# A change to a kernel

A Trainium2 kernel in raw Bass. Each change is traced through the code before it is run; then its result is given, and at the end why.

## The inputs

From the reference program:

~~~python
kernel_name = 'mk_prb_d1_jaxref_r4_aa847f'
_drawn_inputs = setup_inputs
def setup_inputs(seed: int=0):
    np.random.seed(seed)
    _w = jnp.asarray
    def _L0_attn_setup():
        import jax, jax.numpy as jnp
        import numpy as np
        import math
        THETA = 500.0
        SCALE = 1.0
        NUM_HEADS = 16
        def apply_rope(t, theta=THETA, scale=SCALE):
            D = t.shape[-1]
            L = t.shape[-2]
            half = D // 2
            freqs = 1.0 / theta ** (jnp.arange(half, dtype=jnp.float32) / half)
            angles = scale * jnp.arange(L, dtype=jnp.float32)[:, None] * freqs[None, :]
            cos = jnp.cos(angles)
            sin = jnp.sin(angles)
            t1, t2 = (t[..., :half], t[..., half:])
            return jnp.concatenate([t1 * cos - t2 * sin, t1 * sin + t2 * cos], axis=-1)
        key = jax.random.key(seed)
        k1, k2, k3 = jax.random.split(key, 3)
        B, L, Dm = (2, 1024, 256)
        x = jax.random.normal(k1, (B, L, Dm), dtype=jnp.float32)
        w_qkv = jax.random.normal(k2, (Dm, 3 * Dm), dtype=jnp.float32) * (1.0 / math.sqrt(Dm))
        b_qkv = jnp.zeros((3 * Dm,), dtype=jnp.float32)
        w_out = jax.random.normal(k3, (Dm, Dm), dtype=jnp.float32) * (1.0 / math.sqrt(Dm))
        b_out = jnp.zeros((Dm,), dtype=jnp.float32)
        return {'x': x, 'w_qkv': w_qkv, 'b_qkv': b_qkv, 'w_out': w_out, 'b_out': b_out}
    _L0_attn_in = _L0_attn_setup()
    def _L0_ffn_setup():
        import jax, jax.numpy as jnp
        import numpy as np
        B, S, D, T = (4, 1024, 256, 8)
        key = jax.random.key(seed)
        k1, k2, k3, k4 = jax.random.split(key, 4)
        x = jax.random.normal(k1, (B, S, D), dtype=jnp.float32)
        tile_sigs = jax.random.normal(k2, (T, D), dtype=jnp.float32)
        bound = 1.0 / np.sqrt(D)
        W = jax.random.uniform(k3, (T, D, D), minval=-bound, maxval=bound, dtype=jnp.float32)
        b = jax.random.uniform(k4, (T, D), minval=-bound, maxval=bound, dtype=jnp.float32)
        return {'x': x, 'tile_sigs': tile_sigs, 'W': W, 'b': b}
    _L0_ffn_in = _L0_ffn_setup()
    _d = {'L0_attn_x': _L0_attn_in['x'], 'L0_attn_w_qkv': _L0_attn_in['w_qkv'], 'L0_attn_b_qkv': _L0_attn_in['b_qkv'], 'L0_attn_w_out': _L0_attn_in['w_out'], 'L0_attn_b_out': _L0_attn_in['b_out'], 'L0_ffn_tile_sigs': _L0_ffn_in['tile_sigs'], 'L0_ffn_W': _L0_ffn_in['W'], 'L0_ffn_b': _L0_ffn_in['b']}
    _x0 = _d['L0_attn_x']
    _d['L0_attn_x'] = jax.random.normal(jax.random.fold_in(jax.random.key(seed), 1), (2, 2048, 256), dtype=_x0.dtype)
    del _x0
    return _d
def setup_inputs(seed=0):
    import zlib
    import numpy as np
    out = dict(_drawn_inputs(seed))
    spreads = {'L0_attn_b_qkv': (0.0, 0.1), 'L0_attn_b_out': (0.0, 0.1)}
    factors = {}
    for name, (base, spread) in spreads.items():
        noise = np.random.default_rng([zlib.crc32(name.encode()), seed]).standard_normal(out[name].shape)
        drawn = base * np.exp(spread * noise) if base else spread * noise
        out[name] = jnp.asarray(drawn.astype(out[name].dtype))
    for name, factor in factors.items():
        out[name] = (out[name] * factor).astype(out[name].dtype)
    return out
~~~

## The kernel

This version passes the check below. Parts that the changes do not touch are left out, as marked.

~~~python
from contextlib import ExitStack
import numpy as np
import concourse.bass as bass
from concourse import mybir
ALU = mybir.AluOpType
ACT = mybir.ActivationFunctionType
F32 = mybir.dt.float32
BF16 = mybir.dt.bfloat16
I32 = mybir.dt.int32
AX_X = mybir.AxisListType.X
P = 128
B, L, D = 2, 2048, 256
H = 16
DH = D // H
T = 8
THETA = 500.0
EPS = 1e-5
TOKENS = B * L
TILES = TOKENS // P
KD = D // P
GROUP = 512
GT = GROUP // P
GROUPS = L // GROUP
MB = 2 * KD
PARTS = 3
SLOTS = B * H
KT = L // P
QC = L // 512
HEAD_BUFS = 4
WIDE = 3
LEAD = 5
P_BUFS = 3
RS = 6 * DH
PAIRS = ((0, 0), (0, 1), (0, 2), (1, 0), (1, 1), (2, 0))
RA = RS + PARTS
LOG_P = P.bit_length() - 1
VW = 32
NT = TILES + T
FFN_TILES = (2, 2, 1, 1)
BODY_TILES = sum(FFN_TILES)
def build_tables():
    half = DH // 2
# ... lines 43 to 46 left out
    rope = np.stack([np.tile(np.concatenate([cos, cos]), (heads, 1)), np.tile(np.concatenate([-sin, sin]), (heads, 1))]).astype(np.float32)
# ... lines 48 to 58 left out
    before = (p < p.T).astype(np.float32)
    upto = np.tril(np.ones((T, T), np.float32)).reshape(1, -1).repeat(P, 0)
    tile_row = (P * np.arange(NT, dtype=np.float32))[None, :].repeat(P, 0)
# ... lines 62 to 64 left out
def routed_attention_kernel(nc, x, w_qkv, b_qkv, w_out, b_out, sigs_t, ffn_w, ffn_b,
                            bqk_cols, rope, ident, swap, pick, rank, dispatch, token_id, out):
    parts_dram = nc.dram_tensor("qk_parts", (PARTS, 2 * D, TOKENS), BF16, kind="Internal").ap()
    xn_dram = nc.dram_tensor("xn", (TOKENS, D), F32, kind="Internal").ap()
    id_dram = nc.dram_tensor("token_of_row", (NT * P, 1), I32, kind="Internal").ap()
    y_dram = nc.dram_tensor("ffn_sorted", (NT * P, D), F32, kind="Internal").ap()
    with ExitStack() as top:
        def keep(name, shape, dt=F32):
            return top.enter_context(nc.sbuf_tensor(name, shape, dt))
        v_sb = keep("v_sb", [P, TILES, D])
# ... lines 75 to 80 stand in the diff
        wout_sb = keep("wout_sb", [P, KD, D])
        bout_row = keep("bout_row", [P, D])
        dispatch_sb = keep("dispatch_sb", [P, P + T * T + NT + 1])
        id_sb = keep("id_sb", [P, TILES], I32)
# ... lines 85 to 95 stand in the diff
        sp.dma_start(q_st[r * DH:(r + 1) * DH, :], parts_dram[qa, bass.ds(row, DH), cols]).then_inc(signal, 16)
# ... lines 97 to 103 stand in the diff
    DRAIN = 4
    VN = D + T
    with ExitStack() as ctx:
        def sb(name, shape, dt=F32):
            return ctx.enter_context(nc.sbuf_tensor(name, shape, dt))
        def sem(name):
            return ctx.enter_context(nc.semaphore(name))
# ... lines 111 to 116 left out
        cos_sb = sb("cos_sb", [P, TOKENS])
        sin_sb = sb("sin_sb", [P, TOKENS])
# ... lines 119 to 139 left out
        rest = [sb(f"rest{i}", [P, GROUP]) for i in range(4)]
        parts = [sb(f"parts{i}", [P, PARTS, MB, GROUP], BF16) for i in range(2)]
        xt_ps = [ctx.enter_context(nc.psum_tensor(f"xt_ps{k}", [P, GROUP], F32)) for k in range(KD)]
        qk_ps = [ctx.enter_context(nc.psum_tensor(f"qk_ps{k}", [P, GROUP], F32)) for k in range(2)]
        sw_ps = [ctx.enter_context(nc.psum_tensor(f"sw_ps{k}", [P, GROUP], F32)) for k in range(2)]
        v_ps = [ctx.enter_context(nc.psum_tensor(f"v_ps{k}", [P, 512], F32)) for k in range(2)]
        norm_in = sem("norm_in")
        weights_in = sem("weights_in")
# ... lines 148 to 153 stand in the diff
        stats_done = sem("stats_done")
        moments_done = sem("moments_done")
        std_done = sem("std_done")
        rstd_done = sem("rstd_done")
# ... lines 158 to 164 stand in the diff
        v_done = sem("v_done")
        gate_step = sem("gate_step")
# ... lines 167 to 169 left out
        qsin_done = sem("qsin_done")
        roped_done = sem("roped_done")
# ... lines 172 to 179 stand in the diff
        def exists(i, s):
# ... lines 181 to 186 stand in the diff
            return i * 2 + s // MB
        def bodies(engine, step):
            for s in range(BODY):
                step(0, s)
            with engine.Fori(1, BODIES - 1) as i:
                for s in range(BODY):
                    step(i, s)
            for s in range(BODY + DRAIN):
# ... lines 195 to 198 left out
        def _(sp):
            def const(to, of, signal):
                sp.dma_start(to, of).then_inc(signal, 16)
            def load_x(i, s):
                G, g = group(i, s), s // MB % 2
                if later(G, 2):
                    sp.wait_ge(xn_done, G - 1)
                sp.dma_start(x_sb[g][:], rows(x_view, G)).then_inc(x_in[g], 16)
            def step(i, s):
                if s % MB or not exists(i, s):
                    return
# ... lines 210 to 231 stand in the diff
                sp.wait_ge(parts_out[g], 16 * PARTS * BODIES)
        @block.scalar
        def _(act):
            act.dma_start(bqk_raw[:], bqk_cols).then_inc(small_in, 16)
            act.dma_start(sig_sb[:], sigs_t.rearrange("(k p) t -> p k t", p=P)).then_inc(small_in, 16)
            act.dma_start(wvs_sb[:, :, 0:D], w_qkv[:, 2 * D:3 * D].rearrange("(k p) n -> p k n", p=P)).then_inc(small_in, 16)
# ... lines 238 to 244 stand in the diff
                nc.scalar.activation(std[:], moments[:, :, 1], ACT.Sqrt, bias=eps_col[:]).then_inc(std_done, 1)
            def copy_xt(i, s):
                G, g = group(i, s), s // MB % 2
# ... lines 248 to 250 left out
                for k in range(KD):
                    last = nc.scalar.copy(xt_sb[g][:, k, :], xt_ps[k][:])
                last.then_inc(xt_done, 1)
# ... lines 254 to 270 left out
            def step(i, s):
# ... lines 272 to 277 left out
                if s % MB == 1 and group_exists(i, s + MB):
                    std_dev(i, s + MB)
                if s % MB == 3 and group_exists(i, s + MB):
                    copy_xt(i, s + MB)
# ... lines 282 to 284 left out
            bodies(act, step)
        @block.gpsimd
# ... lines 287 to 292 stand in the diff
            pool.dma_start(wout_sb[:], w_out.rearrange("(k p) n -> p k n", p=P)).then_inc(late_in, 16)
            pool.dma_start(pick_sb[:], pick).then_inc(late_in, 16)
            pool.dma_start(bout_row[:], b_out.partition_broadcast(P)).then_inc(late_in, 16)
            pool.dma_start(dispatch_sb[:], dispatch).then_inc(late_in, 16)
            pool.dma_start(id_sb[:], token_id).then_inc(late_in, 16)
# ... lines 298 to 303 stand in the diff
                pool.wait_ge(roped_done, n + 1)
                pool.sem_inc(qk_seen, 1)
                nc.gpsimd.tensor_tensor(qcos[s % 2][:], qk_sb[s % 2][:], cos_sb[:, bass.ds(G * GROUP, GROUP)],
                                        ALU.mult).then_inc(qcos_done, 1)
            def less_hi(i, s):
                n, g, m = i * BODY + s, s // MB % 2, s % MB
                pool.wait_ge(hi_done, n + 1)
                pool.wait_ge(lo_done, n + 1)
                nc.gpsimd.tensor_tensor(rest[s % 4][:], roped[s % 2][:], parts[g][:, 0, m, :],
                                        ALU.subtract).then_inc(rest_done, 1)
            def step(i, s):
# ... lines 315 to 320 left out
        def _(dve):
# ... lines 322 to 327 left out
            def norm(i, s):
                G, g = group(i, s), s // MB % 2
                dve.wait_ge(x_in[g], (i + s // BODY) * 16 + 16)
                for t in range(GT):
                    last = nc.vector.bn_stats(stats[:, t, :], x_sb[g][:, t, :])
# ... lines 333 to 338 left out
            def norm_rest(i, s):
# ... lines 340 to 346 left out
                for t in range(GT):
                    last = nc.vector.tensor_scalar(xn_sb[g][:, t, :], x_sb[g][:, t, :], moments[:, t, 0:1],
# ... lines 349 to 356 left out
            def route(i, s):
                G = group(i, s)
                dve.wait_ge(v_done, (G + 1) * GT + 2)
                nc.vector.tensor_reduce(gmax[:], gate[:], AX_X, ALU.max).then_inc(gate_step, 1)
                dve.wait_ge(gate_step, G * 4 + 1)
                for t in range(GT):
                    last = nc.vector.scalar_tensor_tensor(ranked[:, t, :], gate[:, t, :], gmax[:, t:t + 1], rank_row[:],
                                                          ALU.is_equal, ALU.mult)
                last.then_inc(gate_step, 1)
                dve.wait_ge(gate_step, G * 4 + 2)
                nc.vector.tensor_reduce(first[:], ranked[:], AX_X, ALU.max).then_inc(gate_step, 1)
                dve.wait_ge(gate_step, G * 4 + 3)
                for t in range(GT):
                    last = nc.vector.tensor_scalar(onehot[:, bass.ds(G * GT + t, 1), :].rearrange("p a e -> p (a e)"),
                                                   rank_row[:], first[:, t:t + 1], None, ALU.is_equal)
# ... lines 372 to 377 stand in the diff
                dve.wait_ge(roped_done, n + 1)
                nc.vector.tensor_tensor(qsin[s % 2][:], sw_ps[s % 2][:], sin_sb[:, bass.ds(G * GROUP, GROUP)],
                                        ALU.mult).then_inc(qsin_done, 1)
# ... lines 381 to 383 left out
                nc.vector.tensor_tensor(roped[s % 2][:], qcos[s % 2][:], qsin[s % 2][:], ALU.add).then_inc(roped_done, 1)
            def lo_part(i, s):
                n, g, m = i * BODY + s, s // MB % 2, s % MB
                dve.wait_ge(rest_done, n + 3)
                dve.wait_ge(mid_done, n + 1)
                nc.vector.tensor_tensor(parts[g][:, 2, m, :], rest[s % 4][:], parts[g][:, 1, m, :],
                                        ALU.subtract).then_inc(lo_done, 1)
            def step(i, s):
# ... lines 392 to 404 left out
            dve.wait_ge(small_in, 16 * 6)
            nc.vector.tensor_scalar(spos[:], sig_sb[:], 0.0, None, ALU.is_gt).then_inc(signs_done, 1)
            nc.vector.tensor_scalar(sneg[:], sig_sb[:], 0.0, None, ALU.is_lt).then_inc(signs_done, 1)
            nc.vector.tensor_copy(bqk[:, 0:KD], bqk_raw[:, 0:KD]).then_inc(consts_done, 1)
            nc.vector.tensor_scalar(bqk[:, KD:MB], bqk_raw[:, KD:MB], float(DH) ** -0.5, None, ALU.mult).then_inc(consts_done, 1)
            dve.wait_ge(signs_done, 2)
            nc.vector.tensor_tensor(wvs_sb[:, :, D:VN], spos[:], sneg[:], ALU.subtract).then_inc(signs_done, 1)
            dve.wait_ge(norm_in, 16)
# ... lines 413 to 418 stand in the diff
            def transposes(i, s):
                G, g = group(i, s), s // MB % 2
# ... lines 421 to 423 left out
                for k in range(KD):
                    for t in range(GT):
                        last = nc.tensor.transpose(xt_ps[k][:, t * P:(t + 1) * P], xn_sb[g][:, t, k * P:(k + 1) * P],
                                                   ident_sb[:])
                last.then_inc(xt_mm, 1)
            def project(i, s):
# ... lines 430 to 432 left out
                if exists(i, s - 2):
                    pe.wait_ge(qk_done, i * BODY + s - 1)
                for k in range(KD):
                    last = nc.tensor.matmul(qk_ps[s % 2][:], wqk_sb[:, k, m * P:(m + 1) * P], xt_sb[g][:, k, :],
                                            start=(k == 0), stop=(k == KD - 1))
# ... lines 438 to 443 stand in the diff
                                            start=(k == 0), stop=(k == KD - 1))
                last.then_inc(v_mm, 1)
            def swap_halves(i, s):
                pe.wait_ge(qk_done, i * BODY + s + 1)
                pe.wait_ge(qsin_done, i * BODY + s + 1)
                nc.tensor.matmul(sw_ps[s % 2][:], swap_sb[:], qk_sb[s % 2][:], start=True, stop=True).then_inc(swap_mm, 1)
            def step(i, s):
                if exists(i, s):
                    project(i, s)
                if s % MB == MB - 1 and group_exists(i, s + MB):
                    transposes(i, s + MB)
                if exists(i, s - 1):
                    project_v(i, s - 1)
                    swap_halves(i, s - 1)
# ... lines 458 to 468 stand in the diff
    FETCHES = 3
    FFN_TURN_AT = (3, 7)
    FFN_AT = (5, 9)
    O_AT = 2
# ... lines 473 to 479 stand in the diff
        def psum(name, shape):
# ... lines 481 to 495 stand in the diff
        upto_rows = sb("upto_rows", [P, T, T])
        end_row = sb("end_row", [P, T])
        start_row = sb("start_row", [P, T])
        place = sb("place", [P, TILES, T])
        place_own = sb("place_own", [P, TILES, T])
        place_sum = sb("place_sum", [P, TILES])
        row_of = sb("row_of", [P, TILES], I32)
        past = sb("past", [P, NT, T])
        past_count = sb("past_count", [P, NT])
        expert = sb("expert", [P, NT])
        tile_of = sb("tile_of", [P, TILES], I32)
        id_place_part = sb("id_place_part", [P, TILES])
        id_place = sb("id_place", [P, TILES], I32)
        token_of = sb("token_of", [P, NT], I32)
        tile_idx = sb("tile_idx", [P, NT, 2], I32)
        no_ids = sb("no_ids", [P, NT], I32)
# ... lines 512 to 518 stand in the diff
        rden = sb("rden", [P, KT])
        st_ps = [psum(f"st_ps{i}", [P, L // 2]) for i in range(2)]
# ... lines 521 to 528 stand in the diff
        exp_done = sem("exp_done")
# ... lines 530 to 534 left out
        wide_read = sem("wide_read")
# ... lines 536 to 542 stand in the diff
        ids_zero_out = sem("ids_zero_out")
# ... lines 544 to 562 left out
        def known(slot, n):
            return isinstance(slot, int) and slot == n
# ... lines 565 to 592 left out
        def _(sp):
# ... lines 594 to 597 left out
            def store_ffn(m, c):
                t = m * BODY_TILES + c
                sp.wait_ge(ffn_done, t + 1 + BODY_TILES)
                rows = y_dram[t * P:(t + 1) * P, :] if isinstance(m, int) else y_view[bass.ds(t, 1)].rearrange("n p d -> (n p) d")
                sp.dma_start(rows, y_tile[c % 2][:]).then_inc(y_stored[c % 2], 16)
# ... lines 603 to 607 left out
                            store_ffn(stores, c)
# ... lines 609 to 614 stand in the diff
            sp.dma_start(token_of[:], id_dram.rearrange("(p n) a -> p (n a)", p=P)).then_inc(ids_in, 16)
            load_body(0, 1, None)
            with sp.Fori(2, H // HEAD_BUFS) as j:
                load_body(0, j, j - 2)
            with sp.Fori(0, H // HEAD_BUFS) as j:
                load_body(1, j, j + (H // HEAD_BUFS - 2))
            m = NT // BODY_TILES
            for c in range(NT % BODY_TILES):
                store_ffn(m, c)
            for c in range(2):
# ... lines 625 to 637 stand in the diff
                nc.gpsimd.tensor_copy(vh[u][:, :, 0:DH], v_sb[:, b * KT:(b + 1) * KT, bass.ds(h * DH, DH)]).then_inc(vh_done, 1)
            def fetch(m, c):
# ... lines 640 to 642 left out
                nc.gpsimd.tensor_copy(idx[c][:, 1:3], tile_idx[:, bass.ds(t, 1), :].rearrange("p a n -> p (a n)")).then_inc(idx_done, 1)
# ... lines 644 to 672 left out
        def _(act):
# ... lines 674 to 678 left out
            def slot_work(slot, i, u):
                for kt in range(KT):
                    if kt >= P_BUFS:
                        act.wait_ge(pv_mm, slot * KT + kt - P_BUFS + 1)
                    for half in range(2):
                        act.wait_ge(st_mm, slot * 2 * KT + 2 * kt + half + 1)
                        nc.scalar.activation(probs[kt % P_BUFS][:, half * (L // 2):(half + 1) * (L // 2)], st_ps[half][:],
                                             ACT.Exp).then_inc(exp_done, 1)
                    if kt == TURN_AT + 1 and not known(slot, SLOTS - 1):
# ... lines 688 to 690 left out
            load_shift(0, 0)
# ... lines 692 to 703 stand in the diff
                nc.vector.tensor_reduce(maxima[:, qt, j:j + 1], wide_ps[k % WIDE][:], AX_X, ALU.max).then_inc(wide_read, 1)
            def shift_chain(step, slot, maxima, last_read):
                part = [shift[:, a * KT:(a + 1) * KT] for a in range(PARTS)]
                if step == 0:
                    dve.wait_ge(wide_read, last_read)
                    ins = nc.vector.tensor_reduce(neg_max[:], maxima[:], AX_X, ALU.max, negate=True)
                else:
                    dve.wait_ge(shift_step, slot * 6 + step)
                    if step == 1:
                        ins = nc.vector.tensor_copy(part[0], neg_max[:])
                    elif step == 2:
                        ins = nc.vector.tensor_tensor(shift_rest[:, 0, :], neg_max[:], part[0], ALU.subtract)
                    elif step == 3:
                        ins = nc.vector.tensor_copy(part[1], shift_rest[:, 0, :])
                    elif step == 4:
                        ins = nc.vector.tensor_tensor(shift_rest[:, 1, :], shift_rest[:, 0, :], part[1], ALU.subtract)
                    else:
                        ins = nc.vector.tensor_copy(part[2], shift_rest[:, 1, :])
# ... lines 722 to 729 left out
            def take_o(slot, use, k):
# ... lines 731 to 734 left out
                nc.vector.tensor_tensor(o_sb[:].rearrange("p (q c) n -> p c q n", c=KT // QC)[:, :, :, bass.ds(slot * DH, DH)],
                                        turned[:, :, 0:DH].rearrange("p (c q) d -> p c q d", q=QC),
                                        rden[:].rearrange("p (c q) -> p c q", q=QC).unsqueeze(3).broadcast_to([P, KT // QC, QC, DH]),
                                        ALU.mult).then_inc(wide_read, 1)
# ... lines 739 to 741 left out
            def take_ffn(t, m, use, k, c):
                dve.wait_ge(wide_mm, use)
                dve.wait_ge(y_stored[c % 2], (m * (BODY_TILES // 2) + c // 2) * 16 + 16)
# ... lines 745 to 783 stand in the diff
                last_read = None
                for kt in range(KT):
                    ahead, qt = target(kt)
                    for j in range(QC):
# ... lines 788 to 793 stand in the diff
                    if kt == KT - LEAD - 1:
                        last_read = first + k
                    if kt == O_AT and not known(slot, 0):
                        take_o(slot - 1, first + k + 1, k)
                        k += 1
                    for n, c in enumerate(ffn):
                        if kt == FFN_TURN_AT[n]:
                            take_turned(first + k + 1, k, c)
                            k += 1
                        if kt == FFN_AT[n]:
                            take_ffn((i - 1) * BODY_TILES + c, i - 1, first + k + 1, k, c)
                            k += 1
# ... lines 806 to 817 stand in the diff
                if qt == KT:
                    take_shift(0, k + 1, k)
                    k += 1
            bodies(dve, slot_work)
# ... lines 822 to 833 stand in the diff
                    q0 = half * (L // 2) + c * 512
                    last = nc.tensor.matmul(st_ps[half][:, c * 512:(c + 1) * 512], k_st[u][0:RA, kt * P:(kt + 1) * P],
                                            q_st[u][0:RA, q0:q0 + 512], start=True, stop=True)
                last.then_inc(st_mm, 1)
            def values(slot, u, kt):
                if kt == 0:
                    if not known(slot, 0):
                        pe.wait_ge(o_read, slot)
                    pe.wait_ge(vh_done, slot + 1)
                pe.wait_ge(exp_done, slot * 2 * KT + 2 * kt + 2)
                for c in range(QC):
                    last = nc.tensor.matmul(o_ps[VW * c:VW * (c + 1), :], vh[u][:, kt, :], probs[kt % P_BUFS][:, c * 512:(c + 1) * 512],
# ... lines 846 to 850 left out
            def turn_o(slot, k):
                pe.wait_ge(o_read, slot + 1)
                for c in range(QC):
                    mm = nc.tensor.matmul(wide_ps[k % WIDE][:, c * QC * PICK:(c + 1) * QC * PICK], o_acc[:, c * P:(c + 1) * P],
                                          pick_sb[:], start=True, stop=True)
                mm.then_inc(wide_mm, 1)
            def turn_tokens(m, k, c):
                pe.wait_ge(fetch_in[c], (m + 1) * 16 * FETCHES)
                for a in range(KD):
                    mm = nc.tensor.transpose(wide_ps[k % WIDE][:, a * P:(a + 1) * P], xs[c][:].rearrange("p (q k) -> p k q", k=KD)[:, a, :], ident_sb[:])
                mm.then_inc(wide_mm, 1)
            def feed_forward(k, c, turned):
                pe.wait_ge(wide_read, turned)
                for a in range(KD):
                    mm = nc.tensor.matmul(wide_ps[k % WIDE][:, 0:D], xs_t[c % 2][:, a * P:(a + 1) * P], w_tile[c][:, a * D:(a + 1) * D],
                                          start=(a == 0), stop=(a == KD - 1))
                mm.then_inc(wide_mm, 1)
            def slot_work(slot, i, u):
# ... lines 869 to 872 left out
                for kt in range(KT):
                    ahead, qt = target(kt)
# ... lines 875 to 890 left out
                    for n, c in enumerate(ffn):
# ... lines 892 to 896 left out
                        if kt == FFN_AT[n]:
# ... lines 898 to 900 left out
                    if kt == TURN_AT and not known(slot, SLOTS - 1):
                        pe.wait_ge(wide_read, free_at(slot, i, u, k))
# ... lines 903 to 915 stand in the diff
                    pe.wait_ge(stack_in[qt // KT], 16 * LOADS)
                for j in range(QC):
# ... lines 918 to 923 stand in the diff
                    turn_shift(0, k)
                    k += 1
            bodies(pe, slot_work)
            pe.wait_ge(wide_read, base(SLOTS, BODIES, 0))
            turn_o(SLOTS - 1, 0)
def stage_c(nc, x, out, o_sb, ffn_sb, ident_sb, wout_sb, bout_row):
    BUFS = 4
    AHEAD = 2
    LAG = 1
    with ExitStack() as ctx:
        def sb(name, shape, dt=F32):
            return ctx.enter_context(nc.sbuf_tensor(name, shape, dt))
        def sem(name):
            return ctx.enter_context(nc.semaphore(name))
# ... lines 938 to 942 left out
        ot_ps = [ctx.enter_context(nc.psum_tensor(f"ot_ps{i}", [P, 512], F32)) for i in range(BUFS)]
        y_ps = [ctx.enter_context(nc.psum_tensor(f"y_ps{i}", [P, 512], F32)) for i in range(BUFS)]
# ... lines 945 to 1075 left out
~~~

## The check

Each version is built for the chip and then run in the instruction-level simulator with its race detector on. The run must end, and the outputs must be finite and agree with the reference within bounds. A version can fail by a data race, a semaphore race, a deadlock, NaN or inf, wrong values, a read of memory that it has not written, or a refusal by the build. The simulator fills memory that was never written with NaN and refuses most reads of bytes that still belong to an earlier tile. The race detector takes semaphore waits and drains, with what follows from them, as order. Queue order serves between TensorE's matmuls and transposes, except in the row-tile case below; on another engine it does not order a compute instruction's write after an earlier compute instruction's read, whatever the distance. It also counts as data races, when nothing orders them, two engines on one PSUM bank and 32-partition quadrant, reads included; two matmuls from different row tiles of one tiling mode into one bank and quadrant; and two Pool instructions in which different Q7 cores both read or both write the same 16 partitions, the cores being counted from each operand's start partition. A wait on an engine's compute instruction covers its earlier compute instructions. Most reads of SBUF or PSUM bytes last written under another tensor's name are refused, padding included.

## Change 1, to the kernel above

~~~diff
--- before.py
+++ after.py
@@ -75,6 +75,10 @@
         q_st = [keep(f"q_st{i}", [P, L], BF16) for i in range(HEAD_BUFS)]
         k_st = [keep(f"k_st{i}", [P, L], BF16) for i in range(HEAD_BUFS)]
         stack_in = [top.enter_context(nc.semaphore(f"stack_in{i}")) for i in range(HEAD_BUFS)]
+        vh = [keep(f"vh{i}", [P, KT, VW]) for i in range(HEAD_BUFS)]
+        shift = keep("shift", [P, P], BF16)
+        ones = keep("ones", [P, P], BF16)
+        before = keep("before", [P, P], BF16)
         onehot = keep("onehot", [P, TILES + 1, T], BF16)
         ident_sb = keep("ident_sb", [P, P])
         pick_sb = keep("pick_sb", [P, QC * (DH + 1)])
@@ -85,11 +89,11 @@
         ident_bf = keep("ident_bf", [P, P], BF16)
         stage_a(nc, x, w_qkv, b_qkv, w_out, b_out, sigs_t, bqk_cols, rope, ident, swap, pick, rank, dispatch, token_id,
                 parts_dram, xn_dram, v_sb, onehot, ident_sb, ident_bf, pick_sb, wout_sb, bout_row, dispatch_sb, id_sb,
-                q_st, k_st, stack_in)
+                q_st, k_st, stack_in, vh, shift, ones, before)
         ffn_sb = keep("ffn_sb", [P, TILES, D])
         o_sb = keep("o_sb", [P, KT, SLOTS * DH])
         stage_b(nc, ffn_w, ffn_b, parts_dram, xn_dram, id_dram, y_dram, v_sb, ffn_sb, o_sb, onehot, ident_sb, ident_bf,
-                pick_sb, dispatch_sb, id_sb, q_st, k_st, stack_in)
+                pick_sb, dispatch_sb, id_sb, q_st, k_st, stack_in, vh, shift, ones, before)
         stage_c(nc, x, out, o_sb, ffn_sb, ident_sb, wout_sb, bout_row)
 def load_stacks(sp, parts_dram, q_st, k_st, signal, row, cols):
     for r, (qa, ka) in enumerate(PAIRS):
@@ -97,7 +101,7 @@
         sp.dma_start(k_st[r * DH:(r + 1) * DH, :], parts_dram[ka, bass.ds(row + D, DH), cols]).then_inc(signal, 16)
 def stage_a(nc, x, w_qkv, b_qkv, w_out, b_out, sigs_t, bqk_cols, rope, ident, swap, pick, rank, dispatch, token_id,
             parts_dram, xn_dram, v_sb, onehot, ident_sb, ident_bf, pick_sb, wout_sb, bout_row, dispatch_sb, id_sb,
-            q_st, k_st, stack_in):
+            q_st, k_st, stack_in, vh, shift, ones, before):
     BODY = 2 * MB
     BODIES = B * GROUPS // 2
     LATE = 2 * (B - 1) + 5
@@ -148,6 +152,9 @@
         small_in = sem("small_in")
         tables_in = sem("tables_in")
         late_in = sem("late_in")
+        more_tables_in = sem("more_tables_in")
+        vh_zero = sem("vh_zero")
+        const_rows = sem("const_rows")
         x_in = [sem(f"x_in{i}") for i in range(2)]
         consts_done = sem("consts_done")
         signs_done = sem("signs_done")
@@ -158,7 +165,6 @@
         xn_done = sem("xn_done")
         xt_mm = sem("xt_mm")
         xt_done = sem("xt_done")
-        xn_out = [sem(f"xn_out{i}") for i in range(2)]
         qk_mm = sem("qk_mm")
         qk_done = sem("qk_done")
         v_mm = sem("v_mm")
@@ -172,8 +178,9 @@
         hi_done = sem("hi_done")
         rest_done = sem("rest_done")
         mid_done = sem("mid_done")
+        xn_out = [sem(f"xn_out{i}") for i in range(2)]
+        parts_out = [sem(f"parts_out{i}") for i in range(2)]
         lo_done = sem("lo_done")
-        parts_out = [sem(f"parts_out{i}") for i in range(2)]
         x_view = x.rearrange("b (g t p) d -> (b g) p t d", t=GT, p=P)
         xn_view = xn_dram.rearrange("(g t p) d -> g p t d", t=GT, p=P)
         block = ctx.enter_context(nc.Block())
@@ -181,6 +188,8 @@
             return not isinstance(i, int) or 0 <= i * BODY + s < BODIES * BODY
         def later(G, n):
             return not isinstance(G, int) or G >= n
+        def known_group(G, s, n):
+            return isinstance(G, int) and G == n and s % MB == 0
         def group_exists(i, s):
             return exists(i, s // MB * MB)
         def group(i, s):
@@ -210,22 +219,21 @@
                 G, g = group(i, s), s // MB % 2
                 if group_exists(i, s + 2 * MB):
                     load_x(i, s + 2 * MB)
-                if isinstance(G, int) and G == B * GROUPS - 1:
+                if isinstance(G, int) and G == 2 * BODIES - 2:
                     for k in range(2):
                         sp.wait_ge(parts_out[k], 16 * PARTS * GROUPS // 2)
-                    for h in range(HEAD_BUFS):
-                        load_stacks(sp, parts_dram, q_st[h], k_st[h], stack_in[h], h * DH, slice(0, L))
+                    load_stacks(sp, parts_dram, q_st[0], k_st[0], stack_in[0], 0, slice(0, L))
                 sp.wait_ge(xn_done, G + 1)
                 sp.dma_start(rows(xn_view, G), xn_sb[g][:]).then_inc(xn_out[g], 16)
-                sp.wait_ge(lo_done, (G + 1) * MB + 4)
-                for a in range(PARTS):
+                for a, done, credits in ((0, hi_done, 0), (1, mid_done, 0), (2, lo_done, 4)):
+                    sp.wait_ge(done, (G + 1) * MB + credits)
                     sp.dma_start(parts_dram[a].rearrange("(m p) n -> p m n", p=P)[:, :, bass.ds(G * GROUP, GROUP)],
                                  parts[g][:, a]).then_inc(parts_out[g], 16)
             load_x(0, 0)
             const(ident_sb[:], ident, norm_in)
             const(wqk_sb[:], w_qkv[:, 0:2 * D].rearrange("(k p) n -> p k n", p=P), weights_in)
             load_x(0, MB)
-            const(cos_sb[:, 0:L], rope[0], tables_in)
+            const(cos_sb[:, 0:GROUP], rope[0, :, 0:GROUP], tables_in)
             bodies(sp, step)
             for g in range(2):
                 sp.wait_ge(xn_out[g], 16 * BODIES)
@@ -238,7 +246,7 @@
             act.dma_start(swap_sb[:], swap).then_inc(small_in, 16)
             act.dma_start(bv_row[:], b_qkv[2 * D:3 * D].partition_broadcast(P)).then_inc(small_in, 16)
             act.dma_start(rank_row[:], rank[0, :].partition_broadcast(P)).then_inc(small_in, 16)
-            act.dma_start(sin_sb[:, 0:L], rope[1]).then_inc(tables_in, 16)
+            act.dma_start(sin_sb[:, 0:GROUP], rope[1, :, 0:GROUP]).then_inc(tables_in, 16)
             act.wait_ge(consts_done, 1)
             def std_dev(i, s):
                 act.wait_ge(moments_done, group(i, s) + 1)
@@ -287,6 +295,21 @@
         def _(pool):
             pool.sem_inc(qcos_done, 2)
             pool.sem_inc(rest_done, 2)
+            for n in range(HEAD_BUFS):
+                pool.memset(vh[n][:], 0.0).then_inc(vh_zero, 1)
+            pool.memset(shift[:], 0.0).then_inc(const_rows, 1)
+            pool.memset(ones[:], 1.0).then_inc(const_rows, 1)
+            pool.wait_ge(const_rows, 2)
+            for n in range(HEAD_BUFS):
+                pool.memset(k_st[n][RS:RA, :], 1.0).then_inc(const_rows, 1)
+                pool.wait_ge(const_rows, 3 + n)
+            pool.wait_ge(vh_zero, HEAD_BUFS)
+            for n in range(HEAD_BUFS):
+                pool.memset(vh[n][:, :, DH:DH + 1], 1.0)
+            pool.wait_ge(weights_in, 16)
+            pool.wait_ge(small_in, 16 * 6)
+            for n, table in enumerate((cos_sb, sin_sb)):
+                pool.dma_start(table[:, GROUP:L], rope[n, :, GROUP:L]).then_inc(more_tables_in, 16)
             for b in range(1, B):
                 pool.dma_start(cos_sb[:, b * L:(b + 1) * L], rope[0]).then_inc(late_in, 16)
                 pool.dma_start(sin_sb[:, b * L:(b + 1) * L], rope[1]).then_inc(late_in, 16)
@@ -298,6 +321,8 @@
             pool.wait_ge(tables_in, 32)
             def cos_product(i, s):
                 n, G = i * BODY + s, group(i, s)
+                if known_group(G, s, 1):
+                    pool.wait_ge(more_tables_in, 32)
                 if s == 0 and not isinstance(i, int):
                     pool.wait_ge(late_in, 16 * LATE)
                 pool.wait_ge(qk_done, n + 1)
@@ -372,6 +397,8 @@
                 last.then_inc(gate_step, 1)
             def rope_sum(i, s):
                 n, G = i * BODY + s, group(i, s)
+                if known_group(G, s, 1):
+                    dve.wait_ge(more_tables_in, 32)
                 if s == 0 and not isinstance(i, int):
                     dve.wait_ge(late_in, 16 * LATE)
                 dve.wait_ge(swap_mm, n + 3)
@@ -413,6 +440,7 @@
             nc.vector.tensor_copy(ident_bf[:], ident_sb[:])
             dve.wait_ge(tables_in, 32)
             bodies(dve, step)
+            nc.vector.tensor_copy(before[:], dispatch_sb[:, 0:P])
         @block.tensor
         def _(pe):
             pe.sem_inc(swap_mm, 2)
@@ -438,6 +466,9 @@
                 last.then_inc(qk_mm, 1)
             def project_v(i, s):
                 g, t = s // MB % 2, s % GT
+                if isinstance(i, int) and i * BODY + s == 0:
+                    pe.wait_ge(small_in, 16 * 6)
+                    pe.wait_ge(signs_done, 3)
                 pe.wait_ge(v_done, i * BODY + s + 1)
                 for k in range(KD):
                     last = nc.tensor.matmul(v_ps[s % 2][:, 0:VN], xt_sb[g][:, k, t * P:(t + 1) * P], wvs_sb[:, k, :],
@@ -458,11 +489,9 @@
             pe.wait_ge(norm_in, 16)
             transposes(0, 0)
             pe.wait_ge(weights_in, 16)
-            pe.wait_ge(small_in, 16 * 6)
-            pe.wait_ge(signs_done, 3)
             bodies(pe, step)
 def stage_b(nc, ffn_w, ffn_b, parts_dram, xn_dram, id_dram, y_dram, v_sb, ffn_sb, o_sb, onehot, ident_sb, ident_bf,
-            pick_sb, dispatch_sb, id_sb, q_st, k_st, stack_in):
+            pick_sb, dispatch_sb, id_sb, q_st, k_st, stack_in, vh, shift, ones, before):
     PICK = DH + 1
     SHIFT = PARTS * KT
     LOADS = 2 * len(PAIRS)
@@ -473,7 +502,8 @@
     TURN_AT = KT - LEAD + 1
     FIRST_USES = (KT + LEAD) * QC + 1
     BODIES = SLOTS // HEAD_BUFS
-    PLACE_STEPS = 18
+    PLACE_STEPS = 19
+    COLS = (TILES + 1) * T
     with ExitStack() as ctx:
         def sb(name, shape, dt=F32):
             return ctx.enter_context(nc.sbuf_tensor(name, shape, dt))
@@ -481,15 +511,13 @@
             return ctx.enter_context(nc.psum_tensor(name, shape, F32))
         def sem(name):
             return ctx.enter_context(nc.semaphore(name))
-        vh = [sb(f"vh{i}", [P, KT, VW]) for i in range(HEAD_BUFS)]
         xs = [sb(f"xs{i}", [P, D]) for i in range(BODY_TILES)]
         w_tile = [sb(f"w_tile{i}", [P, KD * D]) for i in range(BODY_TILES)]
         b_tile = [sb(f"b_tile{i}", [P, D]) for i in range(BODY_TILES)]
         idx = [sb(f"idx{i}", [P, FETCHES], I32) for i in range(BODY_TILES)]
         xs_t = [sb(f"xs_t{i}", [P, D]) for i in range(2)]
         y_tile = [sb(f"y_tile{i}", [P, D]) for i in range(2)]
-        before = sb("before", [P, P], BF16)
-        ones = sb("ones", [P, P], BF16)
+        counts = sb("counts", [P, COLS])
         over = sb("over", [P, T], I32)
         tiles_of = sb("tiles_of", [P, T], I32)
         padded = sb("padded", [P, T])
@@ -512,7 +540,6 @@
         probs = [sb(f"probs{i}", [P, L]) for i in range(P_BUFS)]
         chunk_max = [sb(f"chunk_max{i}", [P, KT, QC]) for i in range(2)]
         neg_max = sb("neg_max", [P, KT])
-        shift = sb("shift", [P, P], BF16)
         shift_rest = sb("shift_rest", [P, 2, KT])
         shift_rows = sb("shift_rows", [SHIFT, P], BF16)
         o_acc = sb("o_acc", [P, 512])
@@ -521,8 +548,6 @@
         place_ps = st_ps[0]
         wide_ps = [psum(f"wide_ps{i}", [P, 512]) for i in range(WIDE)]
         o_ps = psum("o_ps", [P, 512])
-        ones_done = sem("ones_done")
-        rows_set = sem("rows_set")
         vh_done = sem("vh_done")
         shift_in = sem("shift_in")
         st_mm = sem("st_mm")
@@ -536,7 +561,6 @@
         shift_step = sem("shift_step")
         shift_read = sem("shift_read")
         rden_done = sem("rden_done")
-        before_set = sem("before_set")
         place_mm = sem("place_mm")
         place_step = sem("place_step")
         ids_zero = sem("ids_zero")
@@ -609,6 +633,8 @@
             y_view = y_dram.rearrange("(n p) d -> n p d", p=P)
             for c in range(2):
                 sp.sem_inc(y_stored[c], 16)
+            for u in range(1, HEAD_BUFS):
+                load_stacks(sp, parts_dram, q_st[u], k_st[u], stack_in[u], u * DH, slice(0, L))
             sp.wait_ge(ids_zero, 1)
             sp.dma_start(id_dram.rearrange("(p n) a -> p (n a)", p=P), no_ids[:]).then_inc(ids_zero_out, 16)
             sp.wait_ge(ids_out, 16 * TILES)
@@ -625,13 +651,7 @@
                 sp.wait_ge(y_stored[c], 16 * (1 + NT // 2))
         @block.gpsimd
         def _(pool):
-            for i in range(HEAD_BUFS):
-                pool.memset(vh[i][:], 0.0).then_inc(ones_done, 1)
-            pool.wait_ge(ones_done, HEAD_BUFS)
-            for i in range(HEAD_BUFS):
-                pool.memset(vh[i][:, :, DH:DH + 1], 1.0).then_inc(ones_done, 1)
             pool.memset(no_ids[:], 0).then_inc(ids_zero, 1)
-            pool.wait_ge(ones_done, 2 * HEAD_BUFS)
             def take_v(b, h, slot, u):
                 if not known(slot, u):
                     pool.wait_ge(o_read, slot - HEAD_BUFS + 1)
@@ -692,12 +712,6 @@
             bodies(act, slot_work)
         @block.vector
         def _(dve):
-            dve.memset(shift[:], 0.0).then_inc(rows_set, 1)
-            for i in range(HEAD_BUFS):
-                dve.memset(k_st[i][RS:RA, :], 1.0).then_inc(rows_set, 1)
-            dve.wait_ge(rows_set, 1 + HEAD_BUFS)
-            nc.vector.tensor_copy(before[:], dispatch_sb[:, 0:P]).then_inc(before_set, 1)
-            dve.memset(ones[:], 1.0).then_inc(before_set, 1)
             dve.sem_inc(ffn_done, BODY_TILES)
             def take_max(slot_base, k, maxima, qt, j):
                 dve.wait_ge(wide_mm, slot_base + k + 1)
@@ -745,39 +759,55 @@
                 nc.vector.tensor_tensor(y_tile[c % 2][:], wide_ps[k % WIDE][:, 0:D], b_tile[c][:], ALU.add).then_inc(ffn_done, 1)
                 dve.wait_ge(ffn_done, t + 1 + BODY_TILES)
                 dve.sem_inc(wide_read, 1)
-            def dispatch_tokens():
-                count = place_ps[:, TILES * T:(TILES + 1) * T]
+            def dispatch_step(step):
+                count = counts[:, TILES * T:COLS]
                 upto = dispatch_sb[:, P:P + T * T].rearrange("p (e f) -> p e f", f=T)
                 tile_row = dispatch_sb[:, P + T * T:P + T * T + NT]
                 own_row = dispatch_sb[:, P + T * T + NT:P + T * T + NT + 1]
-                dve.wait_ge(place_mm, 1)
-                step = 0
-                def done(ins):
-                    nonlocal step
-                    ins.then_inc(place_step, 1)
-                    step += 1
+                if step:
                     dve.wait_ge(place_step, step)
-                done(nc.vector.tensor_scalar(over[:], count, float(P - 1), None, ALU.add))
-                done(nc.vector.tensor_scalar(tiles_of[:], over[:], LOG_P, None, ALU.arith_shift_right))
-                done(nc.vector.tensor_scalar(padded[:], tiles_of[:], float(P), None, ALU.mult))
-                done(nc.vector.tensor_tensor(upto_rows[:], padded[:].unsqueeze(1).broadcast_to([P, T, T]), upto, ALU.mult))
-                done(nc.vector.tensor_reduce(end_row[:], upto_rows[:], AX_X, ALU.add))
-                done(nc.vector.tensor_tensor(start_row[:], end_row[:], padded[:], ALU.subtract))
-                done(nc.vector.tensor_tensor(place[:], place_ps[:, 0:TILES * T].rearrange("p (n e) -> p n e", e=T),
-                                             start_row[:].unsqueeze(1).broadcast_to([P, TILES, T]), ALU.add))
-                done(nc.vector.tensor_tensor(place_own[:], place[:], onehot[:, 0:TILES, :], ALU.mult))
-                done(nc.vector.tensor_reduce(place_sum[:], place_own[:], AX_X, ALU.add))
-                done(nc.vector.tensor_copy(row_of[:], place_sum[:]))
-                done(nc.vector.tensor_scalar(tile_of[:], row_of[:], LOG_P, None, ALU.arith_shift_right))
-                done(nc.vector.tensor_scalar(id_place_part[:], tile_of[:], float(1 - P * NT), None, ALU.mult))
-                done(nc.vector.scalar_tensor_tensor(id_place[:], place_sum[:], float(NT), id_place_part[:], ALU.mult, ALU.add))
-                done(nc.vector.tensor_tensor(past[:], end_row[:].unsqueeze(1).broadcast_to([P, NT, T]),
-                                             tile_row.unsqueeze(2).broadcast_to([P, NT, T]), ALU.is_le))
-                done(nc.vector.tensor_reduce(past_count[:], past[:], AX_X, ALU.add))
-                done(nc.vector.tensor_scalar(expert[:], past_count[:], float(T - 1), None, ALU.min))
-                done(nc.vector.tensor_scalar(tile_idx[:, :, 0:1].rearrange("p n a -> p (n a)"), expert[:], float(P), own_row, ALU.mult, ALU.add))
-                done(nc.vector.tensor_copy(tile_idx[:, :, 1:2].rearrange("p n a -> p (n a)"), expert[:]))
-                assert step == PLACE_STEPS
+                if step == 0:
+                    dve.wait_ge(place_mm, 1)
+                    ins = nc.vector.tensor_copy(counts[:], place_ps[:, 0:COLS])
+                elif step == 1:
+                    ins = nc.vector.tensor_scalar(over[:], count, float(P - 1), None, ALU.add)
+                elif step == 2:
+                    ins = nc.vector.tensor_scalar(tiles_of[:], over[:], LOG_P, None, ALU.arith_shift_right)
+                elif step == 3:
+                    ins = nc.vector.tensor_scalar(padded[:], tiles_of[:], float(P), None, ALU.mult)
+                elif step == 4:
+                    ins = nc.vector.tensor_tensor(upto_rows[:], padded[:].unsqueeze(1).broadcast_to([P, T, T]), upto, ALU.mult)
+                elif step == 5:
+                    ins = nc.vector.tensor_reduce(end_row[:], upto_rows[:], AX_X, ALU.add)
+                elif step == 6:
+                    ins = nc.vector.tensor_tensor(start_row[:], end_row[:], padded[:], ALU.subtract)
+                elif step == 7:
+                    ins = nc.vector.tensor_tensor(place[:], counts[:, 0:TILES * T].rearrange("p (n e) -> p n e", e=T),
+                                                  start_row[:].unsqueeze(1).broadcast_to([P, TILES, T]), ALU.add)
+                elif step == 8:
+                    ins = nc.vector.tensor_tensor(place_own[:], place[:], onehot[:, 0:TILES, :], ALU.mult)
+                elif step == 9:
+                    ins = nc.vector.tensor_reduce(place_sum[:], place_own[:], AX_X, ALU.add)
+                elif step == 10:
+                    ins = nc.vector.tensor_copy(row_of[:], place_sum[:])
+                elif step == 11:
+                    ins = nc.vector.tensor_scalar(tile_of[:], row_of[:], LOG_P, None, ALU.arith_shift_right)
+                elif step == 12:
+                    ins = nc.vector.tensor_scalar(id_place_part[:], tile_of[:], float(1 - P * NT), None, ALU.mult)
+                elif step == 13:
+                    ins = nc.vector.scalar_tensor_tensor(id_place[:], place_sum[:], float(NT), id_place_part[:], ALU.mult, ALU.add)
+                elif step == 14:
+                    ins = nc.vector.tensor_tensor(past[:], end_row[:].unsqueeze(1).broadcast_to([P, NT, T]),
+                                                  tile_row.unsqueeze(2).broadcast_to([P, NT, T]), ALU.is_le)
+                elif step == 15:
+                    ins = nc.vector.tensor_reduce(past_count[:], past[:], AX_X, ALU.add)
+                elif step == 16:
+                    ins = nc.vector.tensor_scalar(expert[:], past_count[:], float(T - 1), None, ALU.min)
+                elif step == 17:
+                    ins = nc.vector.tensor_scalar(tile_idx[:, :, 0:1].rearrange("p n a -> p (n a)"), expert[:], float(P), own_row, ALU.mult, ALU.add)
+                else:
+                    ins = nc.vector.tensor_copy(tile_idx[:, :, 1:2].rearrange("p n a -> p (n a)"), expert[:])
+                ins.then_inc(place_step, 1)
             def slot_work(slot, i, u):
                 first, k, maxima = base(slot, i, u), 0, chunk_max[(u + 1) % 2]
                 ffn = ffn_tiles(slot, i, u)
@@ -788,6 +818,8 @@
                         if searched(slot, kt):
                             take_max(first, k, chunk_max[(u + ahead) % 2], qt, j)
                             k += 1
+                        if known(slot, 0) and kt * QC + j + 1 < PLACE_STEPS:
+                            dispatch_step(kt * QC + j + 1)
                         step = (kt - (KT - LEAD)) * QC + j
                         if 0 <= step < 6 and not known(slot, SLOTS - 1):
                             shift_chain(step, slot + 1, maxima, last_read)
@@ -806,12 +838,13 @@
                     if kt == TURN_AT and not known(slot, SLOTS - 1):
                         take_shift(slot + 1, first + k + 1, k)
                         k += 1
-            dispatch_tokens()
             k = 0
             for qt in range(KT + LEAD):
                 for j in range(QC):
                     take_max(0, k, chunk_max[qt // KT], qt % KT, j)
                     k += 1
+                if qt == TILES // QC:
+                    dispatch_step(0)
                 if qt == KT - 1:
                     for step in range(6):
                         shift_chain(step, 0, chunk_max[0], k)
@@ -822,12 +855,12 @@
             take_o(SLOTS - 1, base(SLOTS, BODIES, 0) + 1, 0)
         @block.tensor
         def _(pe):
-            pe.wait_ge(ones_done, 2 * HEAD_BUFS)
-            pe.wait_ge(rows_set, 1 + HEAD_BUFS)
             def search(k, n, qt, j):
                 nc.tensor.matmul(wide_ps[k % WIDE][:], q_st[n][0:RS, qt * P:(qt + 1) * P], k_st[n][0:RS, j * 512:(j + 1) * 512],
                                  start=True, stop=True).then_inc(wide_mm, 1)
             def scores(slot, u, kt, half):
+                if known(slot, 0) and kt == half == 0:
+                    pe.wait_ge(place_step, 1)
                 if not (known(slot, 0) and kt == 0):
                     pe.wait_ge(exp_done, slot * 2 * KT + 2 * kt + half - 1)
                 for c in range(2):
@@ -903,13 +936,12 @@
                         turn_shift(slot + 1, k)
                         k += 1
                 values(slot, u, KT - 1)
-            pe.wait_ge(before_set, 2)
-            COLS = (TILES + 1) * T
             nc.tensor.matmul(place_ps[:, 0:COLS], before[:], onehot[:], start=True, stop=False)
-            for n in range(TILES):
-                last = nc.tensor.matmul(place_ps[:, (n + 1) * T:COLS], ones[:], onehot[:, n:n + 1, :].broadcast_to([P, TILES - n, T]),
-                                        start=False, stop=(n == TILES - 1))
-            last.then_inc(place_mm, 1)
+            def count_tile(n):
+                mm = nc.tensor.matmul(place_ps[:, (n + 1) * T:COLS], ones[:], onehot[:, n:n + 1, :].broadcast_to([P, TILES - n, T]),
+                                      start=False, stop=(n == TILES - 1))
+                if n == TILES - 1:
+                    mm.then_inc(place_mm, 1)
             k = 0
             for qt in range(KT + LEAD):
                 if qt % KT == 0:
@@ -918,6 +950,8 @@
                     if k >= WIDE:
                         pe.wait_ge(wide_read, k - WIDE + 1)
                     search(k, qt // KT, qt % KT, j)
+                    if qt * QC + j < TILES:
+                        count_tile(qt * QC + j)
                     k += 1
                 if qt == KT:
                     pe.wait_ge(wide_read, k - WIDE + 1)
~~~

### Trace

1. Hunks in order.
- Top level: `vh`, `shift`, `ones`, `before` become `keep` tensors, passed to stages a and b.
- Stage a semaphores: adds `more_tables_in`, `vh_zero`, `const_rows`; moves the declarations of `xn_out`, `parts_out`; adds `known_group`.
- SP: stack load for head 0 only, at G == 6; each part is stored after its own semaphore; the first table DMA is cut to GROUP columns.
- ACT: `sin_sb` is cut likewise.
- Pool: memsets of `vh`, `shift`, `ones`, `k_st` rows; remaining table DMAs.
- Pool and DVE wait on `more_tables_in` at group 1. DVE copies `before` last.
- PE: waits on `small_in` and `signs_done` move into `project_v`.
- Stage b: `PLACE_STEPS` 19, `counts`, removed memsets and their waits, stack loads for heads 1 to 3, dispatch split into steps, place matmuls interleaved with the search, `scores` waits on `place_step`.

2. Space. `vh` is 4·16·32·4 = 8192 bytes, and the three bf16 tensors are 256 each, so stage a grows by 8960 bytes. The visible large tensors of both stages leave well over 10 KiB under the roughly 208 KiB usable. Stage b adds `counts`, 264·4 = 1056 bytes. No near-limit total appears.

3. Pool memsets. Are there Q7 core clashes? `k_st[n][RS:RA, :]` starts at partition 96 and has 3 rows, so the counted core differs from a full memset's. Before it stands `pool.wait_ge(const_rows, 2)`, which follows the `vh`, `shift` and `ones` memsets and covers them all. After each one comes `pool.wait_ge(const_rows, 3 + n)`, values 3, 4, 5, 6, matching 2 plus n+1 increments. The memset of the `vh` ones column follows `pool.wait_ge(vh_zero, HEAD_BUFS)`, value 4. The Trainium skill says consecutive Pool instructions are no barrier between cores; here a wait stands at each partition change. Closed.

4. Tables. Group 0 reads columns 0:512, covered by `tables_in` 32 (one DMA from SP, one from ACT). Columns 512:2048 come by two Pool DMAs, 32 on `more_tables_in`. `known_group(G, s, 1)` holds at i=0, s=4, where G = 0·2+4//4 = 1, on Pool and on DVE. Groups 2 and 3 come later on the same engines. Batch 1 still uses `late_in` at 16·7: two tables plus five others. Pool's new waits on other engines are `weights_in` 16 from SP and `small_in` 96 from ACT's six DMAs, none depending on Pool. No cycle.

5. PE in stage a. `project_v(0, 0)` runs at step s=1 and waits `small_in` 96 and `signs_done` 3 before reading `wvs_sb`. `swap_halves(0, 0)`, the first reader of `swap_sb`, follows it in the same step. `project` needs only `wqk_sb`, guarded by `weights_in`. DVE supplies `signs_done` without PE. Closed.

6. Part stores. Can a part leave before it is written? Credits: `less_hi` waits `hi_done` n+1 for chunk n and `lo_part` waits `mid_done` n+1, so both are uncredited; `lo_done` carries 4. For G=0 the waits are 4, 4, 8, and for G=7 they are 32, 32, 36: all four chunks each time. Three DMAs of 16 per group still feed `parts_out[g]`, so totals do not change, and the final 16·3·4 = 192 is reached. The ACT lines that guard reuse of `parts[g]` are left out; the counts they would see are the same.

7. Stack load at G=6. `parts_out[k]` must reach 16·3·4//2 = 96, groups 0, 2 and 1, 3. By then groups 4 and 5 have been issued too. Could their partial counts fill in for group 2? Writing group 4 into the same `parts[0]` needs group 2's store finished, and SP issued group 4 after `hi_done` reached 20. If that guard holds, groups 2 and 3 had landed already. The earlier place, G=7, had group 6 in flight as well. In stage b, heads 1 to 3 are loaded after SP's final `parts_out` waits. `stack_in[u]` gets 12·16 = 192 = 16·`LOADS` for each.

8. `before` and the other moved constants. `tensor_copy(before[:], dispatch_sb[:, 0:P])` runs after `bodies`; DVE has passed `late_in` 112 inside the Fori, so `dispatch_sb` has landed. The copy has no increment, and PE in stage b reads `before` with `before_set` gone. Only the end of stage a's Block stands between them. The memsets of `vh`, `ones` and `k_st` stand before that end too. That boundary already orders stages sharing SBUF space under other names, so it has to complete each engine's compute instructions. All four names are written under the name read.

9. Place matmuls. `place_ps` is `st_ps[0]`, columns 0:264, 1056 bytes in one bank. The first has start=True over all 264 columns, and `count_tile(n)` accumulates into columns (n+1)·8:264 for n=0..31. The searches between them go to `wide_ps`, other banks, so by the Trainium skill's zero-region rule their start flags do not clear these bits. The last, n=31, comes at qt=7, j=3 and raises `place_mm`.

10. Step 0 on DVE comes at qt == 32//4 = 8, after `take_max` with k=35, which needs `wide_mm` 36; PE has issued n=31 by then. So `place_mm` cannot block. `counts` is copied and `place_step` becomes 1. The next writer of that bank is `scores(0, .., 0, 0)`, which now waits `place_step` 1. This closes both the overwrite and the bank conflict. No earlier write of `st_ps[0]` is printed.

11. Steps 1 to 18: slot 0, kt·4+j+1 < 19, so indices 0 to 17: kt 0..3 entirely, and kt=4 with j=0, 1. Step s waits `place_step` s, and s increments exist. The final value is 19 = `PLACE_STEPS`. Step 1 and step 7 read `counts` from step 0; step 13 reads results of steps 9 and 12; step 17 reads step 16. The contents match the old sequence, with one PSUM copy in front.

12. Could the delay deadlock? Dispatch now needs PE to search through kt=4 of slot 0, and `values(0, ..)` needs `vh_done` 1 from Pool. If Pool waited for `place_step` 19 ahead of `take_v` for slot 0, a cycle would close. Pool's order is in left-out lines; `if not known(slot, u)` shows that first uses of each buffer are treated without an `o_read` wait, consistent with taking them up front. A literal in place of `PLACE_STEPS` there also cannot be checked. SP's wait on `ids_out` now lasts into slot 0 or later, but heads 1 to 3 are loaded before it, and `load_body(0, 1, ..)` is wanted only near the end of slot 3.

13. Forecast. No printed line leaves a new access unordered or a count unmet. The riskiest new access is PE's overwrite of `st_ps[0]` after the split dispatch; `pe.wait_ge(place_step, 1)` closes it. The remaining doubt is Pool's unseen order around `place_step`. A pass is expected.

Verdict before the run: it passes the check (chance of passing: 77 in 100).

### Result

The version passed the check.

## Why change 1 passed

A near version failed with a data race:

~~~text
RaceCondition: Serialization hazard (Pool instruction with Q7 core 6 writing SBUF partitions 96-111 then Pool instruction with Q7 core 0 writing SBUF partitions 96-111): the earlier instruction is Pool instruction #10 and engine Pool is only synchronized with Pool instructions through #4 when the current instruction issues; two Q7 cores both reading, or both writing, the same 16 SBUF partitions at the same time can corrupt data and hang the Pool engine (seen on trn2 hardware). Make the Pool engine wait for the earlier instruction's completion before it issues the current one.
Earlier instruction:
I-485 :  PL Memset out=[dt.bfloat16@ones_set:[[128, 128], [1, 128]]] mode=Const constant=16256 
[cut]
~~~

From that version to this one:

~~~diff
--- before.py
+++ after.py
@@ -153,5 +153,7 @@
         tables_in = sem("tables_in")
         late_in = sem("late_in")
+        more_tables_in = sem("more_tables_in")
         vh_zero = sem("vh_zero")
+        const_rows = sem("const_rows")
         x_in = [sem(f"x_in{i}") for i in range(2)]
         consts_done = sem("consts_done")
@@ -296,8 +298,10 @@
             for n in range(HEAD_BUFS):
                 pool.memset(vh[n][:], 0.0).then_inc(vh_zero, 1)
-            pool.memset(shift[:], 0.0)
-            pool.memset(ones[:], 1.0)
+            pool.memset(shift[:], 0.0).then_inc(const_rows, 1)
+            pool.memset(ones[:], 1.0).then_inc(const_rows, 1)
+            pool.wait_ge(const_rows, 2)
             for n in range(HEAD_BUFS):
-                pool.memset(k_st[n][RS:RA, :], 1.0)
+                pool.memset(k_st[n][RS:RA, :], 1.0).then_inc(const_rows, 1)
+                pool.wait_ge(const_rows, 3 + n)
             pool.wait_ge(vh_zero, HEAD_BUFS)
             for n in range(HEAD_BUFS):
@@ -306,5 +310,5 @@
             pool.wait_ge(small_in, 16 * 6)
             for n, table in enumerate((cos_sb, sin_sb)):
-                pool.dma_start(table[:, GROUP:L], rope[n, :, GROUP:L]).then_inc(tables_in, 16)
+                pool.dma_start(table[:, GROUP:L], rope[n, :, GROUP:L]).then_inc(more_tables_in, 16)
             for b in range(1, B):
                 pool.dma_start(cos_sb[:, b * L:(b + 1) * L], rope[0]).then_inc(late_in, 16)
@@ -319,5 +323,5 @@
                 n, G = i * BODY + s, group(i, s)
                 if known_group(G, s, 1):
-                    pool.wait_ge(tables_in, 64)
+                    pool.wait_ge(more_tables_in, 32)
                 if s == 0 and not isinstance(i, int):
                     pool.wait_ge(late_in, 16 * LATE)
@@ -395,5 +399,5 @@
                 n, G = i * BODY + s, group(i, s)
                 if known_group(G, s, 1):
-                    dve.wait_ge(tables_in, 64)
+                    dve.wait_ge(more_tables_in, 32)
                 if s == 0 and not isinstance(i, int):
                     dve.wait_ge(late_in, 16 * LATE)
~~~

The easiest place to break was the run of Pool memsets moved into stage a. `pool.memset(ones[:], 1.0)` starts at partition 0, so core 6 writes partitions 96-111. `pool.memset(k_st[n][RS:RA, :], 1.0)` starts at `RS` = 96, so core 0 writes that block. The buffers differ; what clashes is two cores writing the same 16 partitions.

In this version both constant memsets raise `const_rows`, and `pool.wait_ge(const_rows, 2)` stands before the first `k_st` memset. Each of the four then increments and is awaited at `3 + n`, that is 3, 4, 5, 6. The wait at 6 also separates the last `k_st` memset from the `vh` ones column, which starts at partition 0 again; `pool.wait_ge(vh_zero, HEAD_BUFS)` would not cover it.

The near version had these memsets with no increment and no wait. Its message names `ones_set`, written with constant 16256 (bf16 1.0), as the earlier instruction, core 6 against core 0 on 96-111. The later instruction is cut; it is likely the first `k_st` memset. The message states the rule: the Pool engine must wait for the earlier instruction's completion. The Trainium skill agrees that consecutive Pool instructions are no barrier between cores. That the other clash, before the ones column, would also be reported without its wait is not run.

On a chip. No chip run of this version is shown, and a pass in the simulator leaves that open.

The trace in hindsight. The forecast was right, and step 3 decided it: it found the core change at partition 96 and the waits at 2 and 3 to 6. Step 12 has one false aside: `load_body(0, 1, ..)` "is wanted only near the end of slot 3". The first search covers slot 1's first 5 row blocks, and `last_read` is set at kt = 10, so slot 4 is first searched at kt = 11 of slot 2; the conclusion stands. Step 2's "well over 10 KiB" and "No near-limit total appears" are false for stage b: the printed tensors live there sum to about 208,500 bytes per partition, which leaves some 4.4 KiB under 208 KiB; they still fit. Steps 6 and 7 rested on the unseen guard of `parts[g]`, step 8 on the block boundary, step 12 on Pool's unseen order. The pass settles these for the checker: no space refusal, race or deadlock arose.

To carry over. When memsets with different start partitions are moved next to each other on Pool, count the cores from each operand's start and check that a completion wait or an explicit drain stands at every change of start that lets different cores write the same 16 partitions, on both sides, even if the tensors differ.
